# A change to a kernel

A Trainium2 kernel in Tile. Each change is traced through the code before it is run; then its result is given, and at the end why.

## The inputs

From the reference program:

~~~python
kernel_name = 'mk_adj_preln_d2_adj_256_1b63d0'
def setup_inputs(seed: int = 0):
    np.random.seed(seed)
    _w = jnp.asarray
    def _rec_inputs():
        import jax
        import jax.numpy as jnp
        _gk = jax.random.key(seed)
        x = -0.000929 + 1 * jax.random.normal(jax.random.fold_in(_gk, 1), (16, 1024, 256), jnp.float32)
        _w = (1.0 + jnp.arange(1024, dtype=jnp.float32)) ** -0.5
        _w = _w / _w.mean()
        _pij = jnp.clip(0.03125 * _w[:, None] * _w[None, :], 0.0, 1.0)
        _a = jax.random.uniform(jax.random.fold_in(_gk, 2), (16, 1024, 1024)) < _pij
        adj = _a.astype(jnp.int32)
        return x, adj
    x, adj = _rec_inputs()
    def _L0_gnn_setup():
        import jax, jax.numpy as jnp
        import numpy as np
        B, N, E, H = (2, 2048, 256, 4)
        DK = E // H
        key = jax.random.key(seed)
        ks = jax.random.split(key, 7)
        xav = lambda k, shape, fan_in, fan_out: jax.random.uniform(k, shape, minval=-1.0, maxval=1.0, dtype=jnp.float32) * np.sqrt(6.0 / (fan_in + fan_out))
        return {'node_embeddings': jax.random.normal(ks[0], (B, N, E), dtype=jnp.float32), 'adjacency_matrices': jax.random.randint(ks[1], (B, N, N), 0, 2, dtype=jnp.int32), 'Wq': xav(ks[2], (H, E, DK), E, DK), 'Wk': xav(ks[3], (H, E, DK), E, DK), 'Wv': xav(ks[4], (H, E, DK), E, DK), 'Wo': xav(ks[5], (E, E), E, E), 'bo': jnp.zeros((E,), dtype=jnp.float32)}
    _L0_gnn_all = _L0_gnn_setup()
    _L0_gnn_in = {k: v for k, v in _L0_gnn_all.items() if k in ('Wq', 'Wk', 'Wv', 'Wo', 'bo', )}
    del _L0_gnn_all
    def _L1_gnn_setup():
        import math
        import jax, jax.numpy as jnp
        import numpy as np
        B, N, E, H = (1, 4096, 256, 8)
        D = E // H
        key = jax.random.key(seed)
        ks = jax.random.split(key, 10)
        s = 1.0 / math.sqrt(E)
        return {'x': jax.random.normal(ks[0], (B, N, E), dtype=jnp.float32), 'adjacency': jax.random.randint(ks[1], (B, N, N), 0, 2, dtype=jnp.int32), 'Wq': jax.random.normal(ks[2], (E, E), dtype=jnp.float32) * s, 'bq': jnp.zeros((E,), dtype=jnp.float32), 'Wk': jax.random.normal(ks[3], (E, E), dtype=jnp.float32) * s, 'bk': jnp.zeros((E,), dtype=jnp.float32), 'Wv': jax.random.normal(ks[4], (E, E), dtype=jnp.float32) * s, 'bv': jnp.zeros((E,), dtype=jnp.float32), 'Wo': jax.random.normal(ks[5], (E, E), dtype=jnp.float32) * s, 'bo': jnp.zeros((E,), dtype=jnp.float32)}
    _L1_gnn_all = _L1_gnn_setup()
    _L1_gnn_in = {k: v for k, v in _L1_gnn_all.items() if k in ('Wq', 'bq', 'Wk', 'bk', 'Wv', 'bv', 'Wo', 'bo', )}
    del _L1_gnn_all
    return {
        "x": x,
        "adj": adj,
        "L0_gnn_Wq": _L0_gnn_in["Wq"],
        "L0_gnn_Wk": _L0_gnn_in["Wk"],
        "L0_gnn_Wv": _L0_gnn_in["Wv"],
        "L0_gnn_Wo": _L0_gnn_in["Wo"],
        "L0_gnn_bo": _L0_gnn_in["bo"],
        "L1_gnn_Wq": _L1_gnn_in["Wq"],
        "L1_gnn_bq": _L1_gnn_in["bq"],
        "L1_gnn_Wk": _L1_gnn_in["Wk"],
        "L1_gnn_bk": _L1_gnn_in["bk"],
        "L1_gnn_Wv": _L1_gnn_in["Wv"],
        "L1_gnn_bv": _L1_gnn_in["bv"],
        "L1_gnn_Wo": _L1_gnn_in["Wo"],
        "L1_gnn_bo": _L1_gnn_in["bo"],
    }
~~~

## The kernel

This version passes the check below.

~~~python
import math
from contextlib import ExitStack
import concourse.bass as bass
import concourse.tile as tile
from concourse import mybir
from concourse.bass import ts
from concourse.masks import make_identity
from concourse._compat import with_exitstack
F32 = mybir.dt.float32
BF16 = mybir.dt.bfloat16
I32 = mybir.dt.int32
F8 = mybir.dt.float8e4
AF = mybir.ActivationFunctionType
ALU = mybir.AluOpType
PSUM = bass.MemoryType.PSUM
P = 128
EPS = 1e-5
HEADS = (4, 8)
LEAD = 2
LARGE = ("k", "q", "values", "end_half")
COUNTS = ("count", "count_added")
SUM_MIN, SUM_MAX = 1e-15, 1e15
BIG = 1e20
MASKED = 1e30
MIN_INIT = 1e28
class Weights:
    pass
def load_weights(nc, const, a):
    w, loads = Weights(), []
    def mat(src, name):
        t = const.tile([P, 2, 256], F32, tag=name, name=name)
        loads.append((t, src.rearrange("(c p) f -> p c f", p=P)))
        return t
    def row(src, name):
        t = const.tile([P, 256], F32, tag=name, name=name)
        loads.append((t, src.partition_broadcast(P)))
        return t
    def col(src, name):
        t = const.tile([P, 2], F32, tag=name, name=name)
        loads.append((t, src.rearrange("(c p) -> p c", p=P)))
        return t
    w.k, w.q, w.v, w.o = [], [], [], []
    def mats(layer):
        for kind, of in (("k", w.k), ("q", w.q), ("v", w.v), ("o", w.o)):
            of.append(mat(a[f"w{kind}{layer}"], f"w{kind}{layer}"))
    mats(0)
    w.bo = [row(a["bo0"], "bo0"), row(a["bo1"], "bo1")]
    w.bq = col(a["bq1"], "bq1")
    w.bk = col(a["bk1"], "bk1")
    w.bv = col(a["bv1"], "bv1")
    mats(1)
    w.ident = const.tile([P, P], F32, tag="ident", name="ident")
    make_identity(nc, w.ident)
    w.ones = const.tile([P, 64], F32, tag="ones", name="ones")
    nc.gpsimd.memset(w.ones, 1.0)
    w.mhalf = const.tile([P, 4], F32, tag="mhalf", name="mhalf")
    nc.gpsimd.memset(w.mhalf, -0.5)
    return w, loads
def fast_program(ctx, tc, a, w, loads, chk):
    nc = tc.nc
    x, adj, out = a["x"], a["adj"], a["out"]
    B, N, E = x.shape
    NT = N // P
    QH = N // 512
    xp = ctx.enter_context(tc.tile_pool(name="xp", bufs=3))
    adjp = ctx.enter_context(tc.tile_pool(name="adjp", bufs=1))
    actp = ctx.enter_context(tc.tile_pool(name="actp", bufs=2))
    work = ctx.enter_context(tc.tile_pool(name="work", bufs=2))
    pp = ctx.enter_context(tc.tile_pool(name="pp", bufs=2))
    small = ctx.enter_context(tc.tile_pool(name="small", bufs=2))
    ps_s = ctx.enter_context(tc.tile_pool(name="ps_s", bufs=3, space=PSUM))
    ps_o = ctx.enter_context(tc.tile_pool(name="ps_o", bufs=1, space=PSUM))
    dram = ctx.enter_context(
        tc.tile_pool(name="dram", bufs=4, space=bass.MemoryType.DRAM)
    )
    nc.vector.memset(chk, 1.0)
    nc.scalar.activation(chk, chk, AF.Identity)
    def psum_pair(name):
        return ps_s.tile([P, 2, 512], F32, tag="ps_s", name=name)
    xs = {}
    def open_x(b, half):
        t = xp.tile([P, 4, E], F32, tag=f"x{half}", name=f"x_{b}_{half}")
        nc.sync.dma_start(t, x[b, ts(half, 512), :].rearrange("(t p) e -> p t e", p=P))
        xs[b, half] = t
    class Mask:
        def __init__(self, b):
            self.b, self.src, self.flipped, self.m = b, {}, {}, {}
        def load(self, t, at=None):
            if at is None:
                at = adjp.tile([P, N], BF16, tag="adj", name=f"adj_{self.b}_{t}")
            self.src[t] = at
            nc.gpsimd.dma_start(at, adj[self.b, ts(t, P), :])
        def flip(self, t, to=None):
            if to is None:
                to = adjp.tile([P, NT, P], BF16, tag="adjT", name=f"adjT_{self.b}_{t}")
            self.flipped[t] = to
            nc.sync.dma_start_transpose(to, self.src.pop(t))
        def put(self, t):
            qh = t // 4
            if t % 4 == 0:
                self.m[qh] = actp.tile(
                    [P, NT, 512], F8, tag="mask", bufs=5, name=f"mask_{self.b}_{qh}"
                )
            nc.scalar.activation(
                self.m[qh][:, :, ts(t % 4, P)], self.flipped.pop(t), AF.Identity,
                bias=w.mhalf[:, 0:1], saturate=False,
            )
        def second(self, u):
            m = self.m[u // 4][:, ts(u % 4, 2), :]
            nc.vector.tensor_scalar(
                m, m, -0.5, 0.5, op0=ALU.not_equal, op1=ALU.subtract, saturate=False
            )
    class Inputs:
        def __init__(self, b, layer):
            self.b, self.layer, self.n = b, layer, f"{b}_{layer}"
            self.hn, self.hT, self.mv, self.rstd, self.shift = {}, {}, {}, {}, {}
            self.qT = {}
        def stats(self, half, tiles=range(4)):
            n = f"{self.n}_{half}"
            if 0 in tiles:
                self.mv[half] = small.tile([P, 4, 2], F32, tag="mv", name=f"mv_{n}")
            mv = self.mv[half]
            for i in tiles:
                stats = small.tile(
                    [P, nc.vector.BN_STATS_DIM], F32, tag="stats", name=f"st_{n}_{i}"
                )
                nc.vector.bn_stats(stats, xs[self.b, half][:, i, :])
                nc.vector.bn_aggr(mv[:, i, :], stats)
            if 3 in tiles:
                ve = small.tile([P, 4], F32, tag="ve", name=f"ve_{n}")
                nc.vector.tensor_scalar_add(ve, mv[:, :, 1], EPS)
                self.rstd[half] = small.tile([P, 4], F32, tag="rstd", bufs=4, name=f"rstd_{n}")
                nc.gpsimd.tensor_tensor(self.rstd[half], ve, w.mhalf, ALU.pow)
                less = small.tile([P, 4], F32, tag="less", name=f"less_{n}")
                nc.vector.tensor_scalar_mul(less, mv[:, :, 0], -1.0)
                self.shift[half] = small.tile([P, 4], F32, tag="shift", bufs=4, name=f"shift_{n}")
                nc.gpsimd.tensor_mul(self.shift[half], less, self.rstd[half])
        def norm(self, half, tiles=range(4)):
            n = f"{self.n}_{half}"
            if 0 in tiles:
                self.hn[half] = work.tile([P, 4, E], F32, tag="hn", bufs=1, name=f"hn_{n}")
            for i in tiles:
                nc.scalar.activation(
                    self.hn[half][:, i, :], xs[self.b, half][:, i, :], AF.Relu,
                    bias=self.shift[half][:, i : i + 1], scale=self.rstd[half][:, i : i + 1],
                )
        def add_bias(self, half):
            rows = xs[self.b, half]
            nc.gpsimd.dma_start(
                rows, w.bo[self.layer].unsqueeze(1).to_broadcast([P, 4, E]), accum_op=ALU.add
            )
        def turn(self, half):
            hn = self.hn.pop(half)
            self.hT[half] = actp.tile([P, 2, 512], F32, tag="hT", name=f"hT_{self.n}_{half}")
            pt = psum_pair(f"ph_{self.n}_{half}")
            for c in range(2):
                for i in range(4):
                    nc.tensor.transpose(pt[:, c, ts(i, P)], hn[:, i, ts(c, P)], w.ident)
            nc.scalar.copy(self.hT[half], pt)
        def kq(self, half, is_q):
            if half == 0 and not is_q:
                self.kT = actp.tile([P, 2, N], F32, tag="kT", name=f"kT_{self.n}")
                self.v = actp.tile([P, NT, E], F32, tag="v", name=f"v_{self.n}")
            if is_q:
                to = self.qT[half] = actp.tile(
                    [P, 2, 512], F32, tag="qT", bufs=3, name=f"qT_{self.n}_{half}"
                )
            else:
                to = self.kT[:, :, ts(half, 512)]
            wt = w.q if is_q else w.k
            pq = psum_pair(f"pq_{self.n}_{half}_{int(is_q)}")
            for m in range(2):
                for c in range(2):
                    nc.tensor.matmul(
                        pq[:, m, :], wt[self.layer][:, c, ts(m, P)], self.hT[half][:, c, :],
                        start=(c == 0), stop=(c == 1),
                    )
            if self.layer == 0:
                if is_q:
                    nc.vector.tensor_copy(to, pq)
                else:
                    nc.scalar.copy(to, pq)
            else:
                for m in range(2):
                    if is_q:
                        nc.vector.tensor_scalar_add(to[:, m, :], pq[:, m, :], w.bq[:, m : m + 1])
                    else:
                        nc.scalar.activation(
                            to[:, m, :], pq[:, m, :], AF.Identity, bias=w.bk[:, m : m + 1]
                        )
        def k(self, half):
            self.kq(half, False)
        def q(self, half):
            self.kq(half, True)
        def values(self, half):
            pv = psum_pair(f"pv_{self.n}_{half}").rearrange("p a (t e) -> p (a t) e", e=E)
            for i in range(4):
                for c in range(2):
                    nc.tensor.matmul(
                        pv[:, i, :], self.hT[half][:, c, ts(i, P)], w.v[self.layer][:, c, :],
                        start=(c == 0), stop=(c == 1),
                    )
            nc.scalar.copy(self.v[:, ts(half, 4), :], pv)
    class Step:
        pass
    class Group:
        def __init__(self, inp, mask, qh, g, half):
            self.inp, self.mask, self.qh, self.g, self.half = inp, mask, qh, g, half
            self.layer = inp.layer
            self.D = E // HEADS[self.layer]
            self.per = P // self.D
            self.scale = 1.0 / math.sqrt(self.D)
            self.n = f"{inp.n}_{qh}_{g}"
            self.n_f = self.per * 512 // P
            self.last = qh == QH - 1 and g == 1
            self.hurry = False
            self.brief = self.last
        def steps(self):
            n_j = NT if self.layer else NT // 2
            for j in range(n_j):
                st = Step()
                st.gr, st.j, st.n, st.last = self, j, f"{self.n}_{j}", j == n_j - 1
                yield st
        def count(self, p, start, stop):
            if start:
                self.s = ps_o.tile([P, 512], F32, tag="pz", name=f"pz_{self.n}")
            for r in range(self.per):
                nc.tensor.matmul(
                    self.s[r * self.D : (r + 1) * self.D, :], w.ones[:, : self.D], p[:, r, :],
                    start=start, stop=stop,
                )
        def count_added(self):
            self.count(self.t, True, True)
        def copy_out(self):
            self.ob = work.tile([P, 512], F32, tag="o", name=f"o_{self.n}")
            nc.scalar.copy(self.ob, self.o)
        def lanes(self, t):
            return t.rearrange("r (c f) -> (r c) f", f=self.n_f)
        def spread(self):
            s = work.tile([P, 512], F32, tag="s", bufs=1, name=f"s_{self.n}")
            nc.scalar.copy(s, self.s)
            sd = dram.tile([self.per, 512], F32, tag=f"sd{self.layer}", name=f"sd_{self.n}")
            nc.sync.dma_start(sd, s.rearrange("(r d) q -> r d q", d=self.D)[:, 0, :])
            self.sn = small.tile([P, self.n_f], F32, tag="sn", name=f"sn_{self.n}")
            nc.sync.dma_start(self.sn, self.lanes(sd))
        def invert(self):
            vn = small.tile([P, self.n_f], F32, tag="vn", name=f"vn_{self.n}")
            nc.vector.reciprocal(vn, self.sn)
            vd = dram.tile([self.per, 512], F32, tag=f"vd{self.layer}", name=f"vd_{self.n}")
            nc.sync.dma_start(self.lanes(vd), vn)
            self.inv = work.tile([P, 512], F32, tag="inv", bufs=1, name=f"inv_{self.n}")
            for r in range(self.per):
                nc.sync.dma_start(
                    self.inv[r * self.D : (r + 1) * self.D, :], vd[r].partition_broadcast(self.D)
                )
        def test(self):
            c = chk[:, : self.n_f]
            for bound, op in ((SUM_MIN, ALU.is_ge), (SUM_MAX, ALU.is_le)):
                nc.vector.scalar_tensor_tensor(
                    out=c, in0=self.sn, scalar=bound, in1=c, op0=op, op1=ALU.mult
                )
        def normalize(self):
            if self.g == 0:
                self.half.cat = work.tile([P, 2, 512], F32, tag="cat", bufs=1, name=f"cat_{self.n}")
            nc.gpsimd.tensor_mul(self.half.cat[:, self.g, :], self.ob, self.inv)
        def finish(self):
            inp, qh = self.inp, self.qh
            inv = work.tile([P, 512], F32, tag="inv", bufs=1, name=f"inv_{self.n}")
            py = psum_pair(f"py_{self.n}").rearrange("p a (t e) -> p (a t) e", e=E)
            rows, cat = xs[inp.b, qh], self.half.cat
            dst = out[inp.b, ts(qh, 512), :].rearrange("(t p) e -> p t e", p=P)
            for h in range(2):
                q = ts(h, 256)
                nc.vector.reciprocal(inv[:, q], self.s[:, q])
                nc.vector.tensor_mul(cat[:, self.g, q], self.ob[:, q], inv[:, q])
                for i in (2 * h, 2 * h + 1):
                    for c in range(2):
                        nc.tensor.matmul(
                            py[:, i, :], cat[:, c, ts(i, P)], w.o[self.layer][:, c, :],
                            start=(c == 0), stop=(c == 1),
                        )
            for h in range(2):
                t = ts(h, 2)
                nc.vector.tensor_add(rows[:, t, :], py[:, t, :], rows[:, t, :])
                nc.sync.dma_start(dst[:, t, :], rows[:, t, :])
        def end_half(self):
            inp, qh = self.inp, self.qh
            py = psum_pair(f"py_{self.n}").rearrange("p a (t e) -> p (a t) e", e=E)
            for i in range(4):
                for c in range(2):
                    nc.tensor.matmul(
                        py[:, i, :], self.half.cat[:, c, ts(i, P)], w.o[self.layer][:, c, :],
                        start=(c == 0), stop=(c == 1),
                    )
            rows = xs[inp.b, qh]
            nc.vector.tensor_add(rows, py, rows)
            if self.layer:
                nc.sync.dma_start(
                    out[inp.b, ts(qh, 512), :].rearrange("(t p) e -> p t e", p=P), rows
                )
    def scores(st):
        gr = st.gr
        D = gr.D
        st.ps = [psum_pair(f"ps_{st.n}_{i}") for i in range(2)]
        st.blocks = []
        for i in range(4):
            r, kt = (i, st.j) if gr.layer else (i % 2, 2 * st.j + i // 2)
            st.blocks.append((r, kt))
            nc.tensor.matmul(
                st.ps[i // 2][:, i % 2, :],
                gr.inp.kT[r * D : (r + 1) * D, gr.g, ts(kt, P)],
                gr.inp.qT[gr.qh][r * D : (r + 1) * D, gr.g, :],
                start=True, stop=True,
            )
    def exponentials(st, between):
        gr = st.gr
        odd = st.j % 2
        st.p = pp.tile([P, 4, 512], F32, tag=f"p{odd}", bufs=2 if odd else 7, name=f"p_{st.n}")
        for i in range(2):
            half = st.p[:, ts(i, 2), :]
            kt = st.blocks[2 * i][1]
            nc.vector.scalar_tensor_tensor(
                out=half,
                in0=gr.mask.m[gr.qh][:, kt, :].unsqueeze(1).to_broadcast([P, 2, 512]),
                scalar=BIG, in1=st.ps[i], op0=ALU.mult, op1=ALU.min,
            )
            nc.scalar.activation(half, half, AF.Exp, scale=gr.scale)
            if i == 0:
                for f in between:
                    f()
    def weigh(st):
        gr = st.gr
        D = gr.D
        if st.j == 0:
            gr.o = ps_o.tile([P, 512], F32, tag="po", name=f"po_{gr.n}")
        for i, (r, kt) in enumerate(st.blocks):
            h = gr.g * gr.per + r
            nc.tensor.matmul(
                gr.o[r * D : (r + 1) * D, :], gr.inp.v[:, kt, h * D : (h + 1) * D],
                st.p[:, i, :], start=(kt == 0), stop=(kt == NT - 1),
            )
    def add_tiles(one, two):
        a, b = one.p[:, 0:2, :], one.p[:, 2:4, :]
        nc.vector.tensor_add(a, a, b)
        engine = nc.vector if one.j else nc.gpsimd
        engine.tensor_add(b, two.p[:, 0:2, :], two.p[:, 2:4, :])
        nc.gpsimd.tensor_add(a, a, b)
        if one.j:
            nc.gpsimd.tensor_add(a, a, one.gr.t)
        one.gr.t = a
    def layer_steps(inp, mask):
        steps = []
        for qh in range(QH):
            half = Step()
            for g in range(2):
                steps += Group(inp, mask, qh, g, half).steps()
        return steps
    class Stream:
        def __init__(self, steps):
            self.steps, self.due = steps, {}
        def large(self, i):
            return any(
                f.__name__ in LARGE for f, _ in self.due.get(i, [])
            )
        def later(self, i, f, *args):
            self.due.setdefault(i, []).append((f, args))
        def rank(self, entry):
            return entry[0].__name__ in ("turn", *LARGE)
        def run(self):
            steps = self.steps
            n = len(steps)
            waiting = []
            for i in range(n + LEAD):
                now = steps[i] if i < n else None
                if i >= LEAD:
                    waiting.append(steps[i - LEAD])
                if now:
                    scores(now)
                copies = []
                if i % 2 or not self.large(i):
                    for st in waiting:
                        weigh(st)
                    for st in waiting:
                        if st.gr.layer:
                            self.count_steps(i, st)
                        if st.last:
                            copies.append(st.gr.copy_out)
                            self.end_group(i, st.gr)
                    waiting = []
                due = self.due.pop(i, [])
                for f, args in due:
                    if f.__name__ in COUNTS:
                        f(*args)
                if now:
                    exponentials(now, copies)
                else:
                    for f in copies:
                        f()
                if i % 2 and 3 <= i <= n and steps[i - 2].gr.layer == 0:
                    add_tiles(steps[i - 3], steps[i - 2])
                for f, args in sorted(due, key=self.rank):
                    if f.__name__ not in COUNTS:
                        f(*args)
            while self.due:
                for f, args in self.due.pop(min(self.due)):
                    f(*args)
        def accumulate(self, one, two):
            nc.gpsimd.dma_start(one, two, accum_op=ALU.add)
        def count_steps(self, i, st):
            gr, j = st.gr, st.j
            if gr.hurry and j >= NT - 2:
                if st.last:
                    self.counted(i, gr)
                gr.count(st.p, False, st.last)
            elif j % 2:
                one = self.steps[i - LEAD - 1].p
                if not gr.brief and j == 7:
                    self.accumulate(gr.two, gr.one)
                nc.gpsimd.tensor_add(one, one, st.p)
                if gr.hurry:
                    self.later(i + 2, gr.count, one, j == 1, False)
                elif j == 1:
                    gr.one = one
                elif j == 3:
                    self.accumulate(one, gr.one)
                    gr.one = one
                    if gr.brief:
                        self.later(i + 6, gr.count, one, True, False)
                elif gr.brief:
                    self.later(i + (4 if j == 5 else 2), gr.count, one, False, st.last)
                elif j == 5:
                    gr.two = one
                else:
                    self.later(i + 3, self.accumulate, one, gr.two)
                    self.later(i + 8, gr.count, one, True, True)
        def counted(self, i, gr):
            for entry in [e for e in self.due.get(i, []) if e[0] == gr.count]:
                self.due[i].remove(entry)
                gr.count(*entry[1])
        def end_group(self, i, gr):
            if gr.hurry:
                for f in (gr.spread, gr.finish, gr.test):
                    self.later(i, f)
                return
            if gr.layer == 0:
                self.later(i + 4, gr.count_added)
                at = 4, 5, 7, 9
            else:
                at = (2, 4, 6, 9) if gr.brief else (8, 10, 12, 15)
            for k, f in zip(at, (gr.spread, gr.invert, gr.normalize)):
                self.later(i + k, f)
            self.later(i + at[1] + 1, gr.test)
            if gr.g == 1:
                self.later(i + at[3], gr.end_half)
    def open_w(n):
        for _ in range(n):
            t, src = loads.pop(0)
            nc.sync.dma_start(t, src)
    masks = [Mask(b) for b in range(B)]
    inputs = [[Inputs(b, layer) for b in range(B)] for layer in range(2)]
    mask, inp = masks[0], inputs[0][0]
    open_x(0, 0)
    stage = [pp.tile([P, 4, N], BF16, tag="p0", bufs=7, name=f"adj_0{i}") for i in range(4)]
    stage_t = pp.tile([P, 4, NT, P], BF16, tag="p1", bufs=2, name="adjT_0")
    def load(u):
        masks[u // NT].load(u % NT, stage[u // 4][:, u % 4, :])
    for u in range(4):
        load(u)
    open_w(3)
    open_x(0, 1)
    inp.stats(0)
    inp.norm(0)
    inp.stats(1)
    inp.turn(0)
    def flip(u):
        masks[u // NT].flip(u % NT, stage_t[:, u, :, :] if u < 4 else None)
    def put(u):
        masks[u // NT].put(u % NT)
    flip(0)
    flip(1)
    open_w(1)
    inp.k(0)
    inp.norm(1)
    for u in range(4, NT):
        load(u)
    inp.q(0)
    inp.turn(1)
    put(0)
    put(1)
    inp.values(0)
    flip(2)
    open_x(1, 0)
    flip(3)
    open_w(5)
    open_x(1, 1)
    inp.k(1)
    put(2)
    put(3)
    inp.q(1)
    inp.values(1)
    open_w(len(loads))
    for half in range(QH):
        inp.add_bias(half)
    def bias_of_v():
        pb = psum_pair("pb")[:, 0, :E]
        for c in range(2):
            nc.tensor.matmul(
                pb, w.bv[:, c : c + 1].to_broadcast([P, P]), w.o[1][:, c, :],
                start=(c == 0), stop=(c == 1),
            )
        nc.vector.tensor_add(w.bo[1], pb, w.bo[1])
    steps = layer_steps(inputs[0][0], masks[0])
    first, second = {0: 0}, {}
    for b in range(B):
        if b + 1 < B:
            first[b + 1] = len(steps)
            steps += layer_steps(inputs[0][b + 1], masks[b + 1])
        second[b] = len(steps)
        steps += layer_steps(inputs[1][b], masks[b])
    for st in steps[-2 * NT :]:
        st.gr.brief = True
    steps[-1].gr.hurry = True
    stream = Stream(steps)
    later = stream.later
    def norms(inp, half, *at):
        for i, f in zip(at, (inp.stats, inp.stats, inp.norm, inp.norm)):
            later(i, f, half, (0, 1) if i in (at[0], at[2]) else (2, 3))
        later(at[3] + 1, inp.add_bias, half)
    def half_inputs(inp, half, *at):
        for i, f in zip(at, (inp.turn, inp.k, inp.q, inp.values)):
            later(i, f, half)
    for u in range(4, 2 * NT):
        if u >= NT:
            later(u - 7, load, u)
        later(u - 4, flip, u)
        later(u - 3, put, u)
    later(9, bias_of_v)
    norms(inputs[0][1], 0, 0, 1, 3, 4)
    half_inputs(inputs[0][1], 0, 5, 6, 8, 10)
    norms(inputs[0][1], 1, 3, 4, 6, 7)
    half_inputs(inputs[0][1], 1, 11, 12, 14, 16)
    for b in range(B - 1):
        mine, a, c = inputs[1][b], first[b + 1], second[b]
        if b == 0:
            norms(mine, 0, a + 3, a + 4, a + 6, a + 7)
            half_inputs(mine, 0, a + 9, a + 10, a + 12, a + 14)
            norms(mine, 1, a + 11, a + 12, a + 14, a + 15)
            half_inputs(mine, 1, c + 1, c + 3, c + 6, c + 4)
            for u in range(NT):
                later(a + 4 + u, masks[b].second, u)
        else:
            norms(mine, 0, a - 15, a - 14, a - 12, a - 11)
            half_inputs(mine, 0, a - 9, a + 2, a + 4, a + 6)
            norms(mine, 1, a - 11, a - 10, a - 8, a - 7)
            half_inputs(mine, 1, a - 3, a + 8, c, a + 12)
        for i, u in zip((2, 4, 8, 10, 12, 16, 20, 26), range(NT)):
            later(c + i, masks[b + 1].second, u)
        if b + 2 < B:
            other, mask = inputs[0][b + 2], masks[b + 2]
            later(a + 1, open_x, b + 2, 0)
            later(a + 11, open_x, b + 2, 1)
            if b == 0:
                norms(other, 0, a + 8, a + 9, a + 10, a + 11)
                half_inputs(other, 0, a + 13, c + 8, c + 12, c + 10)
            else:
                norms(other, 0, a + 11, a + 12, a + 13, a + 15)
                half_inputs(other, 0, c + 1, c + 4, c + 8, c + 12)
            norms(other, 1, c + 1, c + 2, c + 3, c + 5)
            half_inputs(other, 1, c + (13 if b == 0 else 7), c + 16, c + 20, c + 26)
            for i, t in zip((7, 12, 17, 22, 33, 37, 41, 45), range(NT)):
                later(a + i - 5 + (t > 4), mask.load, t)
                later(a + i - 2, mask.flip, t)
                later(a + i, mask.put, t)
        else:
            last, e = inputs[1][b + 1], c + 32
            norms(last, 0, c + 3, c + 4, c + 6, c + 7)
            half_inputs(last, 0, c + 9, c + 12, c + 16, c + 20)
            norms(last, 1, c + 11, c + 12, c + 14, c + 15)
            half_inputs(last, 1, c + 17, c + 24, e + 6, e + 4)
    stream.run()
def verdict(ctx, tc, w, chk):
    nc = tc.nc
    work = ctx.enter_context(tc.tile_pool(name="vwork", bufs=1))
    ps = ctx.enter_context(tc.tile_pool(name="vps", bufs=1, space=PSUM))
    row = work.tile([P, 1], F32, tag="row", name="row")
    nc.vector.tensor_reduce(row, chk, mybir.AxisListType.X, ALU.min)
    tot = ps.tile([1, 1], F32, tag="tot", name="tot")
    nc.tensor.matmul(tot, row, w.ones[:, 0:1], start=True, stop=True)
    bad = work.tile([1, 1], I32, tag="bad", name="bad")
    nc.vector.tensor_scalar(bad, tot, -1.0, float(P), op0=ALU.mult, op1=ALU.add)
    return bad
def careful_program(ctx, tc, a, w):
    nc = tc.nc
    x, adj, out = a["x"], a["adj"], a["out"]
    B, N, E = x.shape
    NT = N // P
    actp = ctx.enter_context(tc.tile_pool(name="cact", bufs=1))
    work = ctx.enter_context(tc.tile_pool(name="cwork", bufs=2))
    small = ctx.enter_context(tc.tile_pool(name="csmall", bufs=4))
    ps_s = ctx.enter_context(tc.tile_pool(name="cps_s", bufs=2, space=PSUM))
    ps_t = ctx.enter_context(tc.tile_pool(name="cps_t", bufs=2, space=PSUM))
    ps_o = ctx.enter_context(tc.tile_pool(name="cps_o", bufs=1, space=PSUM))
    def layer_of(b, layer, xt):
        H = HEADS[layer]
        D = E // H
        per = P // D
        scale = 1.0 / math.sqrt(D)
        hT = actp.tile([P, 2, N], F32, tag="hT", name=f"c_hT_{layer}")
        qT = actp.tile([P, 2, N], F32, tag="qT", name=f"c_qT_{layer}")
        kT = actp.tile([P, 2, N], F32, tag="kT", name=f"c_kT_{layer}")
        v = actp.tile([P, NT, E], F32, tag="v", name=f"c_v_{layer}")
        for t in range(NT):
            n = f"c_{layer}_{t}"
            stats = small.tile([P, nc.vector.BN_STATS_DIM], F32, tag="stats", name=f"st_{n}")
            nc.vector.bn_stats(stats, xt[:, t, :])
            mv = small.tile([P, 2], F32, tag="mv", name=f"mv_{n}")
            nc.vector.bn_aggr(mv, stats)
            ve = small.tile([P, 1], F32, tag="ve", name=f"ve_{n}")
            nc.vector.tensor_scalar_add(ve, mv[:, 1:2], EPS)
            rstd = small.tile([P, 1], F32, tag="rstd", name=f"rstd_{n}")
            nc.gpsimd.tensor_tensor(rstd, ve, w.mhalf[:, 0:1], ALU.pow)
            hn = work.tile([P, E], F32, tag="hn", name=f"hn_{n}")
            nc.vector.tensor_scalar(
                hn, xt[:, t, :], mv[:, 0:1], rstd, op0=ALU.subtract, op1=ALU.mult
            )
            pt = ps_t.tile([P, 2, P], F32, tag="t", name=f"pht_{n}")
            for c in range(2):
                nc.tensor.transpose(pt[:, c, :], hn[:, ts(c, P)], w.ident)
            nc.vector.tensor_scalar_max(hT[:, :, ts(t, P)], pt, 0.0)
        for t in range(NT):
            pv = ps_t.tile([P, E], F32, tag="t", name=f"c_pv_{layer}_{t}")
            for c in range(2):
                nc.tensor.matmul(
                    pv, hT[:, c, ts(t, P)], w.v[layer][:, c, :], start=(c == 0), stop=(c == 1)
                )
            nc.scalar.copy(v[:, t, :], pv)
        for half in range(N // 512):
            for m in range(2):
                for wt, dst in ((w.k[layer], kT), (w.q[layer], qT)):
                    is_q = dst is qT
                    pq = ps_t.tile(
                        [P, 512], F32, tag="t", name=f"c_pq_{layer}_{half}_{m}_{int(is_q)}"
                    )
                    for c in range(2):
                        nc.tensor.matmul(
                            pq, wt[:, c, ts(m, P)], hT[:, c, ts(half, 512)],
                            start=(c == 0), stop=(c == 1),
                        )
                    to = dst[:, m, ts(half, 512)]
                    if layer == 0:
                        nc.vector.tensor_scalar_mul(to, pq, -1.0 if is_q else 1.0)
                    elif is_q:
                        nc.vector.tensor_scalar(
                            to, pq, w.bq[:, m : m + 1], -1.0, op0=ALU.add, op1=ALU.mult
                        )
                    else:
                        nc.vector.tensor_scalar_add(to, pq, w.bk[:, m : m + 1])
        for t in range(NT):
            n = f"c_{layer}_{t}"
            ad = work.tile([P, N], I32, tag="ad", name=f"ad_{n}")
            nc.sync.dma_start(ad, adj[b, ts(t, P), :])
            mask = work.tile([P, N], F32, tag="mask", name=f"mask_{n}")
            nc.gpsimd.tensor_scalar(
                mask, ad, 0.0, MASKED,
                op0=ALU.is_le if layer == 0 else ALU.is_equal, op1=ALU.mult,
            )
            low = small.tile([P, H], F32, tag="low", name=f"low_{n}")
            tot = small.tile([P, H], F32, tag="tot", name=f"tot_{n}")
            o = ps_o.tile([P, H, D], F32, tag="o", name=f"po_{n}")
            for h in range(H):
                c, r0 = h // per, (h % per) * D
                s = ps_s.tile([P, N], F32, tag="s", name=f"ps_{n}_{h}")
                for half in range(N // 512):
                    nc.tensor.matmul(
                        s[:, ts(half, 512)], qT[r0 : r0 + D, c, ts(t, P)],
                        kT[r0 : r0 + D, c, ts(half, 512)], start=True, stop=True,
                    )
                sm = work.tile([P, N], F32, tag="sm", name=f"sm_{n}_{h}")
                nc.vector.tensor_tensor_reduce(
                    out=sm, in0=s, in1=mask, scale=scale, scalar=MIN_INIT,
                    op0=ALU.add, op1=ALU.min, accum_out=low[:, h : h + 1],
                )
                p = work.tile([P, N], F32, tag="p", name=f"p_{n}_{h}")
                nc.scalar.activation(
                    p, sm, AF.Exp, bias=low[:, h : h + 1], scale=-1.0,
                    accum_out=tot[:, h : h + 1],
                )
                for q in range(2):
                    pt = ps_t.tile([P, 4, P], F32, tag="t", name=f"ppt_{n}_{h}_{q}")
                    for k in range(4):
                        nc.tensor.transpose(pt[:, k, :], p[:, ts(4 * q + k, P)], w.ident)
                    sb = work.tile([P, 4, P], F32, tag="pT", name=f"pT_{n}_{h}_{q}")
                    nc.vector.tensor_copy(sb, pt)
                    for k in range(4):
                        kt = 4 * q + k
                        nc.tensor.matmul(
                            o[:, h, :], sb[:, k, :], v[:, kt, h * D : (h + 1) * D],
                            start=(kt == 0), stop=(kt == NT - 1),
                        )
            inv = small.tile([P, H], F32, tag="inv", name=f"inv_{n}")
            nc.vector.reciprocal(inv, tot)
            cat = work.tile([P, E], F32, tag="cat", name=f"cat_{n}")
            nc.vector.tensor_tensor(
                cat.rearrange("p (h d) -> p h d", h=H), o,
                inv.unsqueeze(2).to_broadcast([P, H, D]), ALU.mult,
            )
            pt = ps_t.tile([P, 2, P], F32, tag="t", name=f"pct_{n}")
            for c in range(2):
                nc.tensor.transpose(pt[:, c, :], cat[:, ts(c, P)], w.ident)
            catT = work.tile([P, 2, P], F32, tag="catT", name=f"catT_{n}")
            nc.vector.tensor_copy(catT, pt)
            py = ps_t.tile([P, E], F32, tag="t", name=f"py_{n}")
            for c in range(2):
                nc.tensor.matmul(
                    py, catT[:, c, :], w.o[layer][:, c, :], start=(c == 0), stop=(c == 1)
                )
            y = work.tile([P, E], F32, tag="y", name=f"y_{n}")
            nc.vector.tensor_add(y, py, w.bo[layer])
            nc.vector.tensor_add(xt[:, t, :], xt[:, t, :], y)
    with tc.For_i(0, B, 1) as b:
        xt = actp.tile([P, NT, E], F32, tag="x", name="c_x")
        nc.sync.dma_start(xt, x[b, :, :].rearrange("(t p) e -> p t e", p=P))
        for layer in range(2):
            layer_of(b, layer, xt)
        nc.sync.dma_start(out[b, :, :].rearrange("(t p) e -> p t e", p=P), xt)
@with_exitstack
def kernel_body(
    ctx: ExitStack,
    tc: tile.TileContext,
    x: bass.AP,
    adj: bass.AP,
    wq0: bass.AP,
    wk0: bass.AP,
    wv0: bass.AP,
    wo0: bass.AP,
    bo0: bass.AP,
    wq1: bass.AP,
    bq1: bass.AP,
    wk1: bass.AP,
    bk1: bass.AP,
    wv1: bass.AP,
    bv1: bass.AP,
    wo1: bass.AP,
    bo1: bass.AP,
    out: bass.AP,
):
    nc = tc.nc
    a = dict(
        x=x, adj=adj, wq0=wq0, wk0=wk0, wv0=wv0, wo0=wo0, bo0=bo0, wq1=wq1, bq1=bq1,
        wk1=wk1, bk1=bk1, wv1=wv1, bv1=bv1, wo1=wo1, bo1=bo1, out=out,
    )
    B = x.shape[0]
    const = ctx.enter_context(tc.tile_pool(name="const", bufs=1))
    w, loads = load_weights(nc, const, a)
    chk = const.tile([P, 16], F32, tag="chk", name="chk")
    with ExitStack() as fast, tc.manual_schedule():
        fast_program(fast, tc, a, w, loads, chk)
    bad = verdict(ctx, tc, w, chk)
    flag = nc.values_load(bad[0:1, 0:1], min_val=0, max_val=P)
    with tc.If(flag > 0):
        with ExitStack() as careful:
            careful_program(careful, tc, a, w)
_OUT = ((16, 1024, 256), "float32")
def kernel(**inputs):
    import numpy as _np
    import concourse.bacc as _bacc
    import concourse.tile as _tile
    from concourse import mybir as _mybir
    from concourse.bass_utils import run_bass_kernel_spmd as _run
    def given(name):
        return _np.asarray(inputs[name])
    def heads_last(w):
        return w.transpose(1, 0, 2).reshape(w.shape[1], -1)
    laid = {
        "x": given("x"),
        "adj": given("adj"),
        "wq0": heads_last(given("L0_gnn_Wq")),
        "wk0": heads_last(given("L0_gnn_Wk")),
        "wv0": heads_last(given("L0_gnn_Wv")),
        "wo0": given("L0_gnn_Wo").T,
        "bo0": given("L0_gnn_bo"),
        "wq1": given("L1_gnn_Wq").T,
        "bq1": given("L1_gnn_bq"),
        "wk1": given("L1_gnn_Wk").T,
        "bk1": given("L1_gnn_bk"),
        "wv1": given("L1_gnn_Wv").T,
        "bv1": given("L1_gnn_bv"),
        "wo1": given("L1_gnn_Wo").T,
        "bo1": given("L1_gnn_bo"),
    }
    nc = _bacc.Bacc("TRN2", target_bir_lowering=False, num_devices=1)
    arrays, args = {}, []
    for name, a in laid.items():
        a = _np.ascontiguousarray(a)
        arrays[f"in_{name}_dram"] = a
        args.append(
            nc.dram_tensor(
                f"in_{name}_dram", a.shape, _mybir.dt.from_np(a.dtype), kind="ExternalInput"
            ).ap()
        )
    shape, dtype = _OUT
    args.append(
        nc.dram_tensor(
            "out_0_dram", shape, _mybir.dt.from_np(_np.dtype(dtype)), kind="ExternalOutput"
        ).ap()
    )
    with _tile.TileContext(nc) as tc:
        kernel_body(tc, *args)
    r = _run(nc, [arrays], core_ids=[0])
    return r.results[0]["out_0_dram"]
~~~

## The check

Each version is built for the chip and then run in the instruction-level simulator with its race detector on. The run must end, and the outputs must be finite and agree with the reference within bounds. A version can fail by a data race, a semaphore race, a deadlock, NaN or inf, wrong values, a read of memory that it has not written, or a refusal by the build. The simulator fills memory that was never written with NaN and refuses most reads of bytes that still belong to an earlier tile. Tile gives a tile its slot at its first write; tiles of one tag take their slots in the order in which the code first writes them, while other ready work may be reordered; a deadlock over slots is found when the kernel is built.

## Change 1, to the kernel above

~~~diff
--- before.py
+++ after.py
@@ -122,18 +122,18 @@
             mv = self.mv[half]
             for i in tiles:
                 stats = small.tile(
-                    [P, nc.vector.BN_STATS_DIM], F32, tag="stats", name=f"st_{n}_{i}"
+                    [P, nc.vector.BN_STATS_DIM], F32, tag="stats", bufs=1, name=f"st_{n}_{i}"
                 )
                 nc.vector.bn_stats(stats, xs[self.b, half][:, i, :])
                 nc.vector.bn_aggr(mv[:, i, :], stats)
             if 3 in tiles:
-                ve = small.tile([P, 4], F32, tag="ve", name=f"ve_{n}")
+                ve = small.tile([P, 4], F32, bufs=1, tag="ve", name=f"ve_{n}")
                 nc.vector.tensor_scalar_add(ve, mv[:, :, 1], EPS)
-                self.rstd[half] = small.tile([P, 4], F32, tag="rstd", bufs=4, name=f"rstd_{n}")
+                self.rstd[half] = small.tile([P, 4], F32, tag="rstd", bufs=3, name=f"rstd_{n}")
                 nc.gpsimd.tensor_tensor(self.rstd[half], ve, w.mhalf, ALU.pow)
-                less = small.tile([P, 4], F32, tag="less", name=f"less_{n}")
+                less = small.tile([P, 4], F32, bufs=1, tag="less", name=f"less_{n}")
                 nc.vector.tensor_scalar_mul(less, mv[:, :, 0], -1.0)
-                self.shift[half] = small.tile([P, 4], F32, tag="shift", bufs=4, name=f"shift_{n}")
+                self.shift[half] = small.tile([P, 4], F32, tag="shift", bufs=3, name=f"shift_{n}")
                 nc.gpsimd.tensor_mul(self.shift[half], less, self.rstd[half])
         def norm(self, half, tiles=range(4)):
             n = f"{self.n}_{half}"
@@ -188,6 +188,13 @@
                         nc.scalar.activation(
                             to[:, m, :], pq[:, m, :], AF.Identity, bias=w.bk[:, m : m + 1]
                         )
+        def test(self):
+            for k in range(self.sums.shape[1] // 32):
+                for bound, op in ((SUM_MIN, ALU.is_ge), (SUM_MAX, ALU.is_le)):
+                    nc.vector.scalar_tensor_tensor(
+                        out=chk, in0=self.sums[:, ts(k, 32)], scalar=bound, in1=chk,
+                        op0=op, op1=ALU.mult,
+                    )
         def k(self, half):
             self.kq(half, False)
         def q(self, half):
@@ -232,8 +239,9 @@
         def count_added(self):
             self.count(self.t, True, True)
         def copy_out(self):
-            self.ob = work.tile([P, 512], F32, tag="o", name=f"o_{self.n}")
-            nc.scalar.copy(self.ob, self.o)
+            if self.g == 0:
+                self.half.cat = work.tile([P, 2, 512], F32, tag="cat", name=f"cat_{self.n}")
+            nc.scalar.copy(self.half.cat[:, self.g, :], self.o)
         def lanes(self, t):
             return t.rearrange("r (c f) -> (r c) f", f=self.n_f)
         def spread(self):
@@ -241,10 +249,15 @@
             nc.scalar.copy(s, self.s)
             sd = dram.tile([self.per, 512], F32, tag=f"sd{self.layer}", name=f"sd_{self.n}")
             nc.sync.dma_start(sd, s.rearrange("(r d) q -> r d q", d=self.D)[:, 0, :])
-            self.sn = small.tile([P, self.n_f], F32, tag="sn", name=f"sn_{self.n}")
+            inp, k = self.inp, 2 * self.qh + self.g
+            if k == 0:
+                inp.sums = small.tile(
+                    [P, 4 * self.n_f], F32, tag=f"sums{self.layer}", bufs=1, name=f"sums_{inp.n}"
+                )
+            self.sn = inp.sums[:, k * self.n_f : (k + 1) * self.n_f]
             nc.sync.dma_start(self.sn, self.lanes(sd))
         def invert(self):
-            vn = small.tile([P, self.n_f], F32, tag="vn", name=f"vn_{self.n}")
+            vn = small.tile([P, self.n_f], F32, tag="vn", bufs=1, name=f"vn_{self.n}")
             nc.vector.reciprocal(vn, self.sn)
             vd = dram.tile([self.per, 512], F32, tag=f"vd{self.layer}", name=f"vd_{self.n}")
             nc.sync.dma_start(self.lanes(vd), vn)
@@ -253,16 +266,9 @@
                 nc.sync.dma_start(
                     self.inv[r * self.D : (r + 1) * self.D, :], vd[r].partition_broadcast(self.D)
                 )
-        def test(self):
-            c = chk[:, : self.n_f]
-            for bound, op in ((SUM_MIN, ALU.is_ge), (SUM_MAX, ALU.is_le)):
-                nc.vector.scalar_tensor_tensor(
-                    out=c, in0=self.sn, scalar=bound, in1=c, op0=op, op1=ALU.mult
-                )
         def normalize(self):
-            if self.g == 0:
-                self.half.cat = work.tile([P, 2, 512], F32, tag="cat", bufs=1, name=f"cat_{self.n}")
-            nc.gpsimd.tensor_mul(self.half.cat[:, self.g, :], self.ob, self.inv)
+            o = self.half.cat[:, self.g, :]
+            nc.gpsimd.tensor_mul(o, o, self.inv)
         def finish(self):
             inp, qh = self.inp, self.qh
             inv = work.tile([P, 512], F32, tag="inv", bufs=1, name=f"inv_{self.n}")
@@ -272,7 +278,7 @@
             for h in range(2):
                 q = ts(h, 256)
                 nc.vector.reciprocal(inv[:, q], self.s[:, q])
-                nc.vector.tensor_mul(cat[:, self.g, q], self.ob[:, q], inv[:, q])
+                nc.vector.tensor_mul(cat[:, self.g, q], cat[:, self.g, q], inv[:, q])
                 for i in (2 * h, 2 * h + 1):
                     for c in range(2):
                         nc.tensor.matmul(
@@ -439,17 +445,18 @@
                 gr.count(*entry[1])
         def end_group(self, i, gr):
             if gr.hurry:
-                for f in (gr.spread, gr.finish, gr.test):
+                for f in (gr.spread, gr.finish, gr.inp.test):
                     self.later(i, f)
                 return
             if gr.layer == 0:
                 self.later(i + 4, gr.count_added)
-                at = 4, 5, 7, 9
+                at = 4, 6, 8, 11
             else:
-                at = (2, 4, 6, 9) if gr.brief else (8, 10, 12, 15)
+                at = (2, 5, 8, 11) if gr.brief else (8, 10, 13, 17)
             for k, f in zip(at, (gr.spread, gr.invert, gr.normalize)):
                 self.later(i + k, f)
-            self.later(i + at[1] + 1, gr.test)
+            if gr.last:
+                self.later(i + (7 if gr.layer else 37), gr.inp.test)
             if gr.g == 1:
                 self.later(i + at[3], gr.end_half)
     def open_w(n):
@@ -542,41 +549,43 @@
     for b in range(B - 1):
         mine, a, c = inputs[1][b], first[b + 1], second[b]
         if b == 0:
-            norms(mine, 0, a + 3, a + 4, a + 6, a + 7)
-            half_inputs(mine, 0, a + 9, a + 10, a + 12, a + 14)
-            norms(mine, 1, a + 11, a + 12, a + 14, a + 15)
+            norms(mine, 0, a + 5, a + 6, a + 8, a + 9)
+            half_inputs(mine, 0, a + 11, a + 12, a + 14, a + 14)
+            norms(mine, 1, a + 13, a + 14, a + 15, c)
             half_inputs(mine, 1, c + 1, c + 3, c + 6, c + 4)
-            for u in range(NT):
-                later(a + 4 + u, masks[b].second, u)
         else:
             norms(mine, 0, a - 15, a - 14, a - 12, a - 11)
-            half_inputs(mine, 0, a - 9, a + 2, a + 4, a + 6)
+            half_inputs(mine, 0, a - 9, a, a + 4, a + 6)
             norms(mine, 1, a - 11, a - 10, a - 8, a - 7)
-            half_inputs(mine, 1, a - 3, a + 8, c, a + 12)
-        for i, u in zip((2, 4, 8, 10, 12, 16, 20, 26), range(NT)):
-            later(c + i, masks[b + 1].second, u)
+            half_inputs(mine, 1, a - 3, a + 8, c, a + 10)
+        for i, u in zip((2, 4, 6, 8, 10, 11, 12, 14), range(NT)):
+            later(a + i, masks[b].second, u)
         if b + 2 < B:
             other, mask = inputs[0][b + 2], masks[b + 2]
             later(a + 1, open_x, b + 2, 0)
             later(a + 11, open_x, b + 2, 1)
             if b == 0:
-                norms(other, 0, a + 8, a + 9, a + 10, a + 11)
-                half_inputs(other, 0, a + 13, c + 8, c + 12, c + 10)
+                norms(other, 0, a + 14, a + 15, c + 2, c + 3)
+                half_inputs(other, 0, c + 5, c + 8, c + 10, c + 14)
+                norms(other, 1, c + 3, c + 4, c + 6, c + 7)
+                half_inputs(other, 1, c + 9, c + 16, c + 20, c + 26)
             else:
                 norms(other, 0, a + 11, a + 12, a + 13, a + 15)
-                half_inputs(other, 0, c + 1, c + 4, c + 8, c + 12)
-            norms(other, 1, c + 1, c + 2, c + 3, c + 5)
-            half_inputs(other, 1, c + (13 if b == 0 else 7), c + 16, c + 20, c + 26)
+                half_inputs(other, 0, c + 1, c + 6, c + 8, c + 10)
+                norms(other, 1, c + 1, c + 2, c + 3, c + 5)
+                half_inputs(other, 1, c + 7, c + 16, c + 20, c + 26)
             for i, t in zip((7, 12, 17, 22, 33, 37, 41, 45), range(NT)):
                 later(a + i - 5 + (t > 4), mask.load, t)
                 later(a + i - 2, mask.flip, t)
                 later(a + i, mask.put, t)
         else:
             last, e = inputs[1][b + 1], c + 32
-            norms(last, 0, c + 3, c + 4, c + 6, c + 7)
-            half_inputs(last, 0, c + 9, c + 12, c + 16, c + 20)
-            norms(last, 1, c + 11, c + 12, c + 14, c + 15)
-            half_inputs(last, 1, c + 17, c + 24, e + 6, e + 4)
+            norms(last, 0, c + 5, c + 6, c + 8, c + 9)
+            half_inputs(last, 0, c + 11, c + 14, c + 16, c + 20)
+            norms(last, 1, c + 13, c + 14, c + 16, c + 17)
+            half_inputs(last, 1, c + 19, c + 24, e + 6, e + 4)
+            for u in range(NT):
+                later(c + 8 + 2 * u, masks[b + 1].second, u)
     stream.run()
 def verdict(ctx, tc, w, chk):
     nc = tc.nc
@@ -752,7 +761,7 @@
     B = x.shape[0]
     const = ctx.enter_context(tc.tile_pool(name="const", bufs=1))
     w, loads = load_weights(nc, const, a)
-    chk = const.tile([P, 16], F32, tag="chk", name="chk")
+    chk = const.tile([P, 32], F32, tag="chk", name="chk")
     with ExitStack() as fast, tc.manual_schedule():
         fast_program(fast, tc, a, w, loads, chk)
     bad = verdict(ctx, tc, w, chk)
~~~

### Trace

1. Hunks in order.
- `stats`, `ve`, `less` go to bufs=1; `rstd`, `shift` go from 4 to 3.
- New `Inputs.test` reads `sums` in 32-column pieces into `chk`.
- `copy_out` writes `cat` (tag "cat", pool bufs 2); tag "o" is gone.
- `spread` writes a slice of `sums{layer}` (bufs=1); `vn` gets bufs=1.
- `Group.test` is removed; `normalize` and `finish` multiply `cat` in place.
- `end_group` has new offsets and one `test` per `Inputs`.
- `norms`, `half_inputs` and `second` are retimed.
- `chk` becomes [P, 32].

2. Timeline. A layer-0 batch has 16 steps and a layer-1 batch 32. first[0]=0, first[1]=16, second[0]=32, first[2]=64, second[1]=80, so c=a+16 and the next a is c+32. Last: second[14]=704, second[15]=736, n=768. A group with last step s ends at i=s+2, which is odd, so `weigh` is not deferred. Layer-0 groups end at a+5, a+9, a+13, a+17; layer-1 groups at c+9, c+17, c+25, c+33.

3. Shapes and space. n_f is 8 in layer 0 and 16 in layer 1, so `sums` is [P,32] or [P,64], with 1 or 2 pieces of 32, matching `chk`. `cat` grows from 4 KiB to 8 KiB and "o" (2×2 KiB) leaves: net zero. The `small` changes are under 1 KiB. All new operands are fp32 in SBUF, legal for GpSimd.

4. Do two slots of "cat" suffice? A slot is taken at `copy_out` of g=0 and freed at `end_half` (i+11 in layer 0, i+17 in layer 1).
- L0 qh0: a+5 to a+20. L0 qh1: a+13 to a+28.
- L1 qh0: c+9=a+25 to c+34. L1 qh1: c+25 to c+50.
- At a+5=c'+37 (c' the previous c): L1 qh0 was freed at c'+34, and L1 qh1 lives to c'+50=a+18. Two tiles are live, which fits.
- At a+13=c'+45: L1 qh1 of the previous batch (to a+18) and L0 qh0 (to a+20) both hold slots. The new `cat` is a third.

5. Check of the c+50 figure. `layer_steps` gives 8 steps per layer-1 group: last steps c+7, c+15, c+23, c+31, so ends are c+9 … c+33, as in step 2. For non-brief groups `at = (8, 10, 13, 17)`, and `self.later(i + at[3], gr.end_half)` gives c+33+17=c+50, which is a+18 of the next block. `brief` needs testing: `self.last = qh == QH - 1 and g == 1` and `self.brief = self.last`. The qh1, g1 group is therefore brief, with `(2, 5, 8, 11)`, and `end_half` falls at c+44=a+12. Step 4 is corrected: L1 qh1 lives c+25 to a+12, and the write at a+13 finds that slot released one step earlier.
- At a+25: L0 qh0 is gone (a+20) and L0 qh1 is live; two tiles.
- At c+25: L0 qh1 is gone (a+28=c+12) and L1 qh0 is live; two tiles.
- Start: allocations at 5, 13, 21, 29 and frees at 20, 28, 36, 44. At 21 the first is free (20); at 29 the second is free (28). At c+9=41 the tile of 21 is free (36). At 57 the tile of 29 is free.
- Tail, with second[15]=e=c+32: b=14 qh0 is freed at c+34, and e+9 allocates with one other live until c+44=e+12. The last 16 steps are brief. qh0 of b=15 lives e+9 to e+34, and qh1 starts at e+25. Two tiles throughout.

6. Readers of x after `end_half`, first block. `end_half` of batch 0 layer 0 is at 20 and 28. With a=16, `norms(mine, 0, a+5…)` starts at 21 and `norms(mine, 1, a+13…)` at 29; both follow the write. For b≥1, a-15=c'+17 with layer 0 of b ending at a'+20=c'+4 and c'+12; half 1 starts at c'+21. Both are later. In the tail, batch 15 ends at c+4 and c+12, and the norms start at c+5 and c+13.

7. x slots (bufs=3 per half). `open_x(b+2, 0)` at a+1 needs x[b-1,0] released. Its last user is L1 qh0 `end_half` at c'+34=a+2, one step after the load is traced. The passing code had c'+17+15=c'+32=a. So at a+1 the tiles x[b-1], x[b], x[b+1] are all live, and x[b+2] is a fourth. First case: b=1, a=64. `open_x(3, 0)` comes at 65, and x[0,0] is read by `end_half` at 32+17+17=66. For half 1, the load at a+11 precedes `end_half` at c'+44=a+12 in the same way; the passing code had c'+33+9=a+10.

8. Does the early load form a cycle? At 65 `nc.sync.dma_start(t, x[...])` waits for the slot. The release needs the store `nc.sync.dma_start(out[...], rows)` in `end_half` at 66, on the same sync queue and traced later. The program runs under `tc.manual_schedule()`. If issue follows trace order per queue, the load blocks the sync queue and the store never issues: a slot deadlock. The check text says only first writes within one tag keep their order and other ready work may be reordered, which would let the store pass the waiting load. The lines of `manual_schedule` are not given, so which rule holds is not shown. The retuned "cat" schedule clears every release by at least one step, while these two x loads miss by one step.

9. Does the store itself depend on the load? It needs `normalize` at c'+30, and `inv` DMAs at c'+27, all before a+1. For half 1: spread c'+35, invert c'+38, normalize c'+41, all before a+11. No data cycle exists; the only link is queue order on sync.

10. `sums` slots. Layer 0: allocated at a+9, last spread at a+21, `test` at a+17+37=a+54. The next allocation is a+48+9=a+57, which is clear. At the start, batch 0 tests at 17+37=54, but batch 1 allocates at 16+5+4=25 with bufs=1. That write must wait for `test` of batch 0, traced at 54. The dependants of the write at 25 include `invert` at 27, `normalize` at 29, `end_half` at 36, and the sync DMAs behind it. `test` of batch 0 needs only spreads up to 21 and `chk`. `chk` is read and written by each `test` in trace order, and batch 0's is the first. With reordering it runs early and frees the slot. In trace order, VectorE's `reciprocal(vn, self.sn)` at 27 waits on the DMA of 25, which waits on a VectorE instruction traced at 54: a cycle. Layer 1: allocated at c+17, tested at c+40, next at c+49 in the tail; clear.

11. Remaining places. The `second(u)` calls at a+2…a+14 follow the last layer-0 read of mask b (step a-1 or earlier) and precede c. In the tail they run c+8…c+22, before e. For "hT" (bufs 2), b≥1: `turn` at c+7 needs the a-3 tile, last read by q at c; `turn` at c+17 needs the c+1 tile, last read at c+10. Both are free. Three `rstd` slots cover at most two live tiles. All four `sums` slices are written before each `test`.

12. Weighing. No shape, space or unwritten-read fault was found. Three places request a slot before its holder's last reader is traced: `sums0` at step 25 (met first), and x at 65 and 75. Under a manual, in-order schedule each is a deadlock found at build; with reordering each resolves. A deadlock over slots is the likelier forecast.

Verdict before the run: it deadlocks (chance of passing: 30 in 100).

### Result

The version deadlocked.

~~~text
DeadlockException: Deadlock detected!
Tile sums_1_0_1014 (needed by I-1015, InstDMACopy from kernel.py::258) is waiting for a slot of tag 'sums0' of pool 'small' (bufs=1); all of that tag's slots are held by sums_0_0_570.
Tile adj_2_2_1088 (needed by I-1089, InstDMACopy from kernel.py::92) is waiting for a slot of tag 'adj' of pool 'adjp' (bufs=1); all of that tag's slots are held by adj_2_1_956.
Tile py_0_0_1_1_1099 (needed by I-1100, InstMatmult from kernel.py::297) is waiting for a slot of tag 'ps_s' of pool 'ps_s' (bufs=3); all of that tag's slots are held by pq_0_1_0_0_1092, ps_1_0_1_1_0_0_1075, ps_1_0_1_1_0_1_1076.
If the tiles on a line above must be live at the same time, raise bufs= for their tag or give some of them another tag.
  line 816, in kernel: with _tile.TileContext(nc) as tc:
~~~

## Trying a fix

Step 10 found it: sums_1_0 asks for the only sums0 slot at 25, while sums_0_0 waits for its test at 54. The test must precede 25. Step 7's x loads, at 65 and 75 before the end_half calls at 66 and 76, share the slip and move too.

~~~diff
--- before.py
+++ after.py
@@ -457,5 +457,5 @@
                 self.later(i + k, f)
             if gr.last:
-                self.later(i + (7 if gr.layer else 37), gr.inp.test)
+                self.later(i + 7, gr.inp.test)
             if gr.g == 1:
                 self.later(i + at[3], gr.end_half)
@@ -563,6 +563,6 @@
         if b + 2 < B:
             other, mask = inputs[0][b + 2], masks[b + 2]
-            later(a + 1, open_x, b + 2, 0)
-            later(a + 11, open_x, b + 2, 1)
+            later(a + 3, open_x, b + 2, 0)
+            later(a + 13, open_x, b + 2, 1)
             if b == 0:
                 norms(other, 0, a + 14, a + 15, c + 2, c + 3)
~~~

Batch 0 now tests at 24, after its last spread at 21 and before the next write of sums0 at 25. The x loads follow the stores at a+2 and a+12, and still precede stats at a+11 and c+1 at the earliest. No space is added. Recounted slots of cat, inv, hn, hT, qT, kT, v and mask fit; the remaining risk is an order that the counts missed. Chance of passing: 87 in 100.

The patched version passed the check.

The pass confirms that the two mended places leave no deadlock or other fault that the check sees; the patched version was not run on a chip. The patch cures the fault for the check. It gives up the late layer-0 test in every batch, though batch 0 alone needed the move, and starts the x loads two steps later. For `b == 0` a free x slot made that unneeded. No run tested the x hunk alone.

## Why change 1 failed

The deciding rule is the message's: a tag's only slot passes on after every reader of its holder has run, and here that last reader was traced behind work that waits for the slot. Before the change `sn` was a tile per group with two slots, and its layer-0 test came two steps after `spread`. The same rule covers the x loads: three slots per half, each freed by the store in `end_half`.

On a chip. The build stops while the instructions are being ordered, so no program exists and nothing reaches a chip.

The trace in hindsight. Step 10 decided it. Step 4's "c+25 to c+50" is false; the brief group frees at c+44, as step 5 corrected, so step 4's third `cat` tile at a+13 does not arise either.

Step 11's "`turn` at c+17" is false: the next `turn` is at a-9 of the following block, c+23. The slot is still free then.

Steps 8, 10 and 12 rested on the unprinted `manual_schedule`. The result settles that the test was not moved ahead to free the slot.

The second suspected fault, that of steps 7 and 8, the x loads at 65 and 75, is absent from the patched version, which loads at a+3 and a+13. Whether it deadlocks alone was not run.

To carry over. When a change under `tc.manual_schedule()` takes slots from a tag, or moves a tile's last reader or a first write, compare the last reader's step with the first write that reuses its slot, for every batch. With one slot that is the next tile's write; with three whose tiles are freed in the order of their first writes, as for x, it is the third after. Where the reader comes later, ask whether it stands in a queue behind work that waits for that write. Include the opening batches, where the spacing (16 steps here) is shorter than in the steady state (48).
